# A change to a kernel

A Trainium2 kernel in Tile. Each change is traced through the code before it is run; then its result is given, and at the end why.

## The inputs

From the reference program:

~~~python
kernel_name = 'mk_flamingo_gated_d2_seqx_r4_1784e0'
~~~

The reference program's inputs, by name, type and shape:

~~~text
x: float32 [4, 512, 512]
itok_BxS_13_99985: int32 [4, 512]
ctx_2048: float32 [4, 512, 512]
g_xattn: float32 [2]
g_ffn: float32 [2]
L0_ffn_w_gate: float32 [2048, 512]
L0_ffn_w_up: float32 [2048, 512]
L0_ffn_w_down: float32 [512, 2048]
L1_xattn_gamma: float32 []
L1_ffn_gate_w: float32 [512, 64]
L1_ffn_bias: float32 [64]
L1_ffn_w_gate: float32 [64, 512, 192]
L1_ffn_w_up: float32 [64, 512, 192]
L1_ffn_w_down: float32 [64, 192, 512]
L1_ffn_ws_gate: float32 [512, 192]
L1_ffn_ws_up: float32 [512, 192]
L1_ffn_ws_down: float32 [192, 512]
~~~

## The kernel

This version passes the check below. Parts that the changes do not touch are left out, as marked.

~~~python
from collections import deque
from contextlib import ExitStack
import concourse.bass as bass
import concourse.tile as tile
from concourse import mybir
from concourse._compat import with_exitstack
from concourse.masks import make_identity, make_upper_triangular
F32 = mybir.dt.float32
BF16 = mybir.dt.bfloat16
F8 = mybir.dt.float8e4
I32 = mybir.dt.int32
AF = mybir.ActivationFunctionType
ALU = mybir.AluOpType
AX = mybir.AxisListType
PSUM = bass.MemoryType.PSUM
DRAM = bass.MemoryType.DRAM
P = 128
B, S, D = 4, 512, 512
T = B * S
NT = T // P
KC = D // P
EPS = 1e-5
NE0 = 4
PER_EXPERT = 25000 // NE0
NS = NT + NE0 - 1
FI = 2048
BLK = 32
EXP_MASK = 0x7F800000
HD = S // 8
E, TOPK, F, GRP = 64, 6, 192, 8
FH = F // 2
KGRP = 4
ROUTE_SCALE = 2.5
CAP = 2 * (512 * TOPK // E)
TP = T + CAP
BIG = 3.0e38
# ... lines 37 to 58 left out
):
    nc = tc.nc
    PE, ACT, DVE, POOL = (getattr(mybir.EngineType, e) for e in ("PE", "Activation", "DVE", "Pool"))
    keep = ctx.enter_context(tc.tile_pool(name="keep", bufs=1))
    small = ctx.enter_context(tc.tile_pool(name="small", bufs=4))
    dram = ctx.enter_context(tc.tile_pool(name="dram", bufs=1, space=DRAM))
    x_rows = dram.tile([T + P, D], F32, name="x_rows")
    h_rows = dram.tile([TP, D + E], F32, name="h_rows")
    more_rows = dram.tile([TP, D], F32, name="more_rows")
    taken = dram.tile([1 + CAP * E + T * TOPK, 1], I32, name="taken")
    def iota(name, shape, pattern, base=0, channel=0, dtype=F32, pool=keep):
        t = pool.tile(shape, dtype, name=name)
        nc.gpsimd.iota(t, pattern=pattern, base=base, channel_multiplier=channel, allow_small_or_imprecise_dtypes=True)
        return t
    tid_i = keep.tile([NT, P], I32, name="tid_i")
    nc.sync.dma_start(tid_i, tok)
    gains = keep.tile([P, 5], F32, name="gains")
# ... lines 76 to 78 left out
    ident = keep.tile([P, P], F32, name="ident")
    make_identity(nc, ident)
    before = keep.tile([P, P], F32, name="before")
    make_upper_triangular(nc, before, val=1.0, diag=False)
    ones = keep.tile([P, P], F32, name="ones")
    nc.vector.memset(ones, 1.0)
    ident_bf = keep.tile([P, P], BF16, name="ident_bf")
# ... lines 86 to 90 left out
    def after(ins, others):
        for other in others:
            tc.add_manual_dep(
                ins.ins, other.ins.name, mybir.DependencyInfo(mybir.DependencyClass.Sync, mybir.DependencyReason.DATA),
                reason="what the table holds",
            )
    def put(table, to, what, by):
        ins = nc.gpsimd.indirect_dma_start(
            out=table[:, :], out_offset=bass.IndirectOffsetOnAxis(ap=to, axis=0), in_=what, in_offset=None
        )
        for other in by[1:]:
            tc.declare_no_dep(ins.ins, other.ins, reason="rows of their own")
        after(ins, by[:1])
        by.append(ins)
    def newton(a, scale=None, small=small):
        n = a.shape[1]
        y = small.tile([P, n], F32, name="ln_y", tag=f"ln_y{n}")
        nc.vector.tensor_scalar(y.bitcast(I32), a.bitcast(I32), 1, None, ALU.logical_shift_right)
        nc.vector.tensor_scalar(y.bitcast(I32), y.bitcast(I32), -1.0, float(0x5F3759DF), ALU.mult, ALU.add)
        t = small.tile([P, n], F32, name="ln_t", tag=f"ln_t{n}")
# ... lines 111 to 117 left out
    def row_sums(pool, rows, sums, i):
        for k, f in enumerate((AF.Identity, AF.Square)):
            waste = pool.tile([P, D], F32, name="waste", bufs=1)
            nc.scalar.activation(waste, rows, f, bias=rows[:, 0:1], scale=-1.0, accum_out=sums[:, k, i : i + 1])
    def row_factors(small, sums, tiles):
        n = len(tiles)
        mean = small.tile([P, 2, n], F32, name="ln_mean", tag=f"ln_mean{n}")
        nc.vector.tensor_scalar(mean, sums, 1.0 / D, None, ALU.mult)
        a = small.tile([P, n], F32, name="ln_a", tag=f"ln_a{n}")
        nc.vector.scalar_tensor_tensor(a, mean[:, 0, :], -1.0, mean[:, 0, :], ALU.mult, ALU.mult)
        nc.vector.scalar_tensor_tensor(a, a, EPS, mean[:, 1, :], ALU.add, ALU.add)
        y = newton(a, small=small)
        shift = small.tile([P, n], F32, name="ln_shift", tag=f"ln_shift{n}")
        for i, rows in enumerate(tiles):
            nc.vector.scalar_tensor_tensor(
                shift[:, i : i + 1], mean[:, 0, i : i + 1], rows[:, 0:1], y[:, i : i + 1], ALU.subtract, ALU.mult
            )
        return [(y[:, i : i + 1], shift[:, i : i + 1]) for i in range(n)]
    def normalized(dst, rows, stats):
        scale, shift = stats
        nc.scalar.activation(dst, rows, AF.Identity, bias=shift, scale=scale)
    context_pool = tc.tile_pool(name="c_pool", bufs=1)
    cT = context_pool.__enter__().tile([P, B * KC, S], F32, name="cT")
    mx_pool = tc.tile_pool(name="mx_pool", bufs=1)
    mxp = mx_pool.__enter__()
    wgT = mxp.tile([P, KC, FI], BF16, name="wgT")
    wuT = mxp.tile([P, KC, FI], BF16, name="wuT")
    wdT = mxp.tile([P, FI // P, D], BF16, name="wdT")
    with (
        tc.tile_pool(name="l0", bufs=2) as wp,
        tc.tile_pool(name="mxw", bufs=2) as qp,
        tc.tile_pool(name="l0_few", bufs=4) as few,
        tc.tile_pool(name="c_rows", bufs=2) as cp,
        tc.tile_pool(name="ps_t", bufs=4, space=PSUM) as ps_t,
        tc.tile_pool(name="ps_m", bufs=4, space=PSUM) as ps_m,
        tc.manual_schedule(engines={PE, ACT, DVE, POOL}),
    ):
        def rows_of(w, wT, rb):
            src = qp.tile([P, 2, D], F32, name="w_src", bufs=4)
            nc.sync.dma_start(src, w[bass.ts(rb, 2 * P), :].rearrange("(j p) d -> p j d", p=P))
            def turn(q):
                q = q.rearrange("p (j d) -> p j d", j=2)
                for k in range(0, KC, 2):
                    ps = ps_t.tile([P, 2, 2, P], BF16, name="w_ps", tag="t")
                    for i in range(2):
                        for j in range(2):
                            nc.tensor.transpose(ps[:, i, j, :], q[:, j, bass.ts(k + i, P)], ident_bf)
                    nc.scalar.copy(wT[:, k : k + 2, bass.ts(rb, 2 * P)], ps.rearrange("p i j q -> p i (j q)"))
            return src.rearrange("p j d -> p (j d)"), turn
        def half_row_of_down(ob, half):
            n = FI // 2
            src = qp.tile([P, n], F32, name="w_src", bufs=4)
            nc.sync.dma_start(src, w_down[bass.ts(ob, P), bass.ts(half, n)])
            def turn(q):
                for c in range(0, n // P, 4):
                    ps = ps_t.tile([P, 4, P], BF16, name="w_ps", tag="t")
                    for i in range(4):
                        nc.tensor.transpose(ps[:, i, :], q[:, bass.ts(c + i, P)], ident_bf)
                    at = half * (n // P) + c
                    nc.scalar.copy(wdT[:, at : at + 4, bass.ts(ob, P)], ps)
            return src, turn
        blocks = [(rows_of, (w, wT, rb)) for rb in range(FI // (2 * P)) for w, wT in ((w_gate, wgT), (w_up, wuT))]
        blocks += [(half_row_of_down, (ob, half)) for ob in range(KC) for half in range(2)]
        sources, rounded = deque(), deque()
        def fetch_weights(n):
            for _ in range(n):
                if left:
                    f, args = left.popleft()
                    sources.append(f(*args))
        def quantize():
            n = 2 * D
            nb = n // BLK
            magic = 1.5 * 2.0 ** (23 - 1)
            while sources:
                src, turn = sources.popleft()
                s3 = src.rearrange("p (k b) -> p k b", b=BLK)
                top = qp.tile([P, nb], F32, name="mx_top")
                nc.vector.tensor_reduce(top, s3, AX.X, ALU.max, apply_absolute_value=True)
                yield 1.21
                nc.vector.tensor_scalar(top.bitcast(I32), top.bitcast(I32), EXP_MASK, None, ALU.bitwise_and)
                inv = qp.tile([P, nb], F32, name="mx_inv")
                nc.vector.tensor_scalar(inv.bitcast(I32), top.bitcast(I32), -1.0, float(254 << 23), ALU.mult, ALU.add)
                wide = qp.tile([P, n], BF16, name="mx_wide")
                nc.scalar.copy(wide.rearrange("p (k b) -> p k b", b=BLK), top.unsqueeze(2).to_broadcast([P, nb, BLK]))
                yield 0.36
                nc.vector.tensor_tensor(s3, s3, inv.unsqueeze(2).to_broadcast([P, nb, BLK]), ALU.mult)
                yield 1.22
                e = qp.tile([P, n], F32, name="mx_e", bufs=1)
                nc.vector.tensor_scalar(e.bitcast(I32), src.bitcast(I32), EXP_MASK, None, ALU.bitwise_and)
                yield 0.69
                nc.vector.tensor_scalar(e, e, 0.25, None, ALU.max)
                yield 0.69
                nc.vector.scalar_tensor_tensor(src, e, magic, src, ALU.mult, ALU.add)
                yield 1.22
                q = qp.tile([P, n], BF16, name="w_q", bufs=3)
                nc.vector.scalar_tensor_tensor(q, e, -magic, src, ALU.mult, ALU.add)
                fetch_weights(1)
                yield 1.22
                nc.vector.tensor_scalar(q, q, 1.5, -1.5, ALU.min, ALU.max)
                yield 0.5
                nc.vector.tensor_mul(q, q, wide)
                rounded.append((turn, q))
                yield 0.69
        left = deque(blocks)
        weights = quantize()
        def some_weights(us):
            while us > 0:
                took = next(weights, None)
                if took is None:
                    return
                us -= took
        def turn_weights():
            if rounded:
                turn, q = rounded.popleft()
                turn(q)
        def turn_context(b):
            c_sb = c_rows.popleft()
            for k in range(KC):
                ps = ps_t.tile([P, D], F32, name="cT_ps", tag="t")
                for s in range(4):
                    nc.tensor.transpose(ps[:, bass.ts(s, P)], c_sb[:, s, bass.ts(k, P)], ident)
                nc.scalar.copy(cT[:, b * KC + k, :], ps)
        zeros = cp.tile([P, D + E], F32, name="zeros", bufs=1)
        nc.vector.memset(zeros, 0.0)
        with tc.tile_pool(name="route0", bufs=1) as rp:
            fetch_weights(1)
            c_rows = deque()
            for b in range(B):
                c_sb = cp.tile([P, 4, D], F32, name="c_sb")
                nc.sync.dma_start(c_sb, cx[bass.ts(b, S), :].rearrange("(j p) d -> p j d", p=P))
                c_rows.append(c_sb)
                if b == 1:
                    fetch_weights(3)
            nc.sync.dma_start(x_rows[:T, :], x[:, :])
            nc.sync.dma_start(x_rows[T:, :], zeros[:, :D])
            nc.sync.dma_start(h_rows[T:TP, :], zeros[:CAP, :])
            nc.sync.dma_start(out[T:TP, :], zeros[:CAP, :D])
            for j in range(NT):
                nc.sync.dma_start(more_rows[bass.ts(j, P), :], zeros[:, :D])
            nc.sync.dma_start(more_rows[T:TP, :], zeros[:CAP, :D])
            taken_by = [nc.sync.dma_start(taken[1 : CAP * E + 1, :].rearrange("(s e) o -> s (e o)", e=E), unused)]
            th = keep.tile([P, 4], F32, name="th")
# ... lines 260 to 267 left out
            eid = rp.tile([NT, P], F32, name="eid")
            hit = rp.tile([NT, P], F32, name="hit")
            tid = rp.tile([NT, P], F32, name="tid")
# ... lines 271 to 275 left out
            eT_ps = ps_t.tile([P, D], F32, name="eT_ps", tag="t")
            nc.tensor.transpose(eT_ps[:, :NT], eid, ident[:NT, :NT])
            hot = rp.tile([P, NT, NE0], F32, name="hot")
# ... lines 279 to 283 left out
            rank_ps = ps_m.tile([P, NT, NE0], F32, name="rank_ps", tag="m")
            nc.tensor.matmul(rank_ps.rearrange("p j e -> p (j e)"), before, hot2, start=True, stop=True)
            tot_ps = ps_m.tile([P, NT, NE0], F32, name="tot_ps", tag="m")
# ... lines 287 to 289 left out
            scan = [rp.tile([P, NT, NE0], F32, name=f"scan{i}") for i in range(2)]
# ... lines 291 to 298 left out
            need_i = rp.tile([P, NE0], I32, name="need_i")
            nc.vector.tensor_scalar(need_i, incl[:, NT - 1, :], float(P - 1), None, ALU.add)
            nc.vector.tensor_scalar(need_i, need_i, 7, None, ALU.logical_shift_right)
            need = rp.tile([P, NE0], F32, name="need")
            nc.vector.tensor_copy(need, need_i)
            first = rp.tile([P, NE0], F32, name="first")
# ... lines 305 to 307 left out
            pos = rp.tile([P, NT, NE0], F32, name="pos")
# ... lines 309 to 314 left out
            place = rp.tile([P, NT], I32, name="place")
            place_f = rp.tile([P, NT], F32, name="place_f")
            nc.vector.tensor_reduce(place_f, pos, AX.X, ALU.add)
            nc.vector.tensor_copy(place, place_f)
            row_i = rp.tile([P, NT], I32, name="row_i")
            nc.vector.tensor_scalar(row_i, place, P - 1, None, ALU.bitwise_and)
            tile_i = rp.tile([P, NT], I32, name="tile_i")
            nc.vector.tensor_scalar(tile_i, place, 7, None, ALU.logical_shift_right)
            hot_tile = rp.tile([P, 2, NT, NS], BF16, name="hot_tile")
# ... lines 324 to 329 left out
            hot_row = rp.tile([P, NT, P], BF16, name="hot_row")
# ... lines 331 to 337 left out
            at_ps = ps_m.tile([P, 2, NS], F32, name="at_ps", tag="m")
            for j in range(NT):
                nc.tensor.matmul(at_ps, hot_row[:, j, :], hot_tile[:, :, j, :], start=j == 0, stop=j == NT - 1)
            own = rp.tile([1, NS], F32, name="own")
            own1 = rp.tile([1, NS], F32, name="own1")
# ... lines 343 to 346 left out
            owner = keep.tile([1, NS], I32, name="owner")
            nc.vector.tensor_scalar(owner, own, float(KC), None, ALU.mult)
            at = rp.tile([P, 2, NS], F32, name="at")
            nc.vector.tensor_copy(at, at_ps)
            number = rp.tile([P, NS], F32, name="number")
            nc.vector.scalar_tensor_tensor(number, at[:, 1, :], float(P), at[:, 0, :], ALU.mult, ALU.add)
            pad = rp.tile([P, NS], F32, name="pad")
            nc.vector.scalar_tensor_tensor(pad, at[:, 1, :], 0.0, pad_no, ALU.is_equal, ALU.mult)
            to_row = keep.tile([P, NS], I32, name="to_row")
            nc.vector.scalar_tensor_tensor(to_row, number, float(-P), pad, ALU.add, ALU.add)
            from_row = keep.tile([P, NS], I32, name="from_row")
            nc.vector.tensor_scalar(from_row, to_row, float(T - 1), None, ALU.min)
        tg_x0, tg_x1, tg_f0, tg_f1 = (th[:, i : i + 1] for i in range(4))
        factors = keep.tile([P, 4], F32, name="factors")
# ... lines 361 to 365 left out
        stages = [{} for _ in range(NS)]
        XS = 11
        def take(i):
            xs = wp.tile([P, D], F32, name="xs", bufs=XS)
            nc.gpsimd.indirect_dma_start(
                out=xs[:, :],
                out_offset=None,
                in_=x[:, :],
                in_offset=bass.IndirectOffsetOnAxis(ap=from_row[:, i : i + 1], axis=0),
            )
            stages[i]["x"] = xs
        def normal(i):
            h = wp.tile([P, D], F32, name="h")
            normalized(h, stages[i].pop("x"), stages[i].pop("stats"))
            stages[i]["h"] = h
        def turned(i, what, name):
            a = stages[i].pop(what)
            ps = ps_t.tile([P, KC, P], F32, name="l0_ps", tag="t")
            for k in range(KC):
                nc.tensor.transpose(ps[:, k, :], a[:, bass.ts(k, P)], ident)
            aT = wp.tile([P, KC, P], F32, name=name)
            nc.scalar.copy(aT, ps)
            stages[i][name] = aT
        def times_context(i, what, name):
# ... lines 390 to 396 left out
            ps = ps_m.tile([P, D], F32, name="l0_mm", tag="m")
# ... lines 398 to 402 left out
        def squashed(i):
            s = wp.tile([P, D], F32, name="s")
            nc.scalar.activation(s, stages[i]["z"], AF.Silu)
            stages[i]["s"] = s
        def gated(i):
            s = stages[i]["s"]
            nc.vector.tensor_mul(s, s, stages[i].pop("z"))
        def add_rows(i):
            y_sb = wp.tile([P, D], F32, name="y_sb")
            nc.scalar.mul(y_sb, stages[i].pop("y"), tg_x0)
            nc.gpsimd.indirect_dma_start(
                out=x_rows[:, :],
                out_offset=bass.IndirectOffsetOnAxis(ap=to_row[:, i : i + 1], axis=0),
                in_=y_sb[:, :],
                in_offset=None,
                compute_op=ALU.add,
            )
        groups = [[0], [1, 2], [3, 4, 5, 6], [7, 8, 9, 10], [11, 12, 13, 14], [15, 16, 17, 18]]
        group_of = {i: g for g in groups for i in g}
        def sums_of(i):
            if i < NS:
                g = group_of[i]
                if i == g[0]:
                    stages[i]["sums"] = few.tile([P, 2, len(g)], F32, name="ln_sums", tag=f"ln_sums{len(g)}")
                row_sums(wp, stages[i]["x"], stages[g[0]]["sums"], i - g[0])
        def factors_from(i):
            if i < NS and group_of[i][0] == i:
                g = group_of[i]
                for j, s in zip(g, row_factors(few, stages[i].pop("sums"), [stages[j]["x"] for j in g])):
                    stages[j]["stats"] = s
# ... lines 433 to 447 left out
        for i in range(-2, NS):
            if i >= 0:
                turned(i, "s", "sT")
            if i + 2 < NS:
                turned(i + 2, "h", "hT")
            waiting = len(rounded)
            if waiting:
                turn_weights()
# ... lines 456 to 468 left out
            if i >= 0:
                add_rows(i)
                if i + XS < NS:
                    take(i + XS)
            sums_of(i + 7)
            some_weights(3.6)
            factors_from(i + 4)
        while rounded or sources:
            some_weights(8.0)
            turn_weights()
    with (
        tc.tile_pool(name="ffn", bufs=2) as fp,
        tc.tile_pool(name="ffn_few", bufs=4) as few,
        tc.tile_pool(name="ps_g", bufs=4, space=PSUM) as ps_g,
        tc.tile_pool(name="ps_a", bufs=2, space=PSUM) as ps_a,
        tc.tile_pool(name="ps_h", bufs=1, space=PSUM) as ps_h,
        tc.tile_pool(name="ps_y", bufs=1, space=PSUM) as ps_y,
        tc.manual_schedule(engines={PE, ACT, DVE, POOL}),
    ):
        stages = [{} for _ in range(NT)]
        def load(j):
            xt = fp.tile([P, D], F32, name="xt", bufs=9)
            nc.sync.dma_start(xt, x_rows[bass.ts(j, P), :])
            stages[j]["x"] = xt
        def block_scales(j, what, n):
            nb = n // BLK
            src = stages[j][what]
            s3 = src.rearrange("p (k b) -> p k b", b=BLK)
            top = fp.tile([P, nb], F32, name="mx_top", tag=f"mx_top{nb}")
            nc.vector.tensor_reduce(top, s3, AX.X, ALU.max, apply_absolute_value=True)
            nc.vector.tensor_scalar(top.bitcast(I32), top.bitcast(I32), EXP_MASK, None, ALU.bitwise_and)
            inv = fp.tile([P, nb], F32, name="mx_inv", tag=f"mx_inv{nb}")
            nc.vector.tensor_scalar(inv.bitcast(I32), top.bitcast(I32), -1.0, float(250 << 23), ALU.mult, ALU.add)
            wide = fp.tile([P, n], BF16, name="mx_wide", tag=f"mx_wide{n}")
            nc.scalar.copy(wide.rearrange("p (k b) -> p k b", b=BLK), top.unsqueeze(2).to_broadcast([P, nb, BLK]))
            stages[j]["mx", what] = inv, wide
        def block_round(j, what, n):
            nb = n // BLK
            src = stages[j].pop(what)
            inv, wide = stages[j].pop(("mx", what))
            q = fp.tile([P, n], F8, name="mx_q", tag=f"mx_q{n}", bufs=1)
            nc.vector.tensor_tensor(
                q.rearrange("p (k b) -> p k b", b=BLK), src.rearrange("p (k b) -> p k b", b=BLK),
                inv.unsqueeze(2).to_broadcast([P, nb, BLK]), ALU.mult, saturate=False,
            )
            most = 7.5 / 64.0
            c = fp.tile([P, n], BF16, name="mx_c", tag=f"mx_c{n}")
            nc.vector.tensor_scalar(c, q, most, -most, ALU.min, ALU.max)
            nc.vector.tensor_tensor(c, c, wide, ALU.mult)
            stages[j]["q", what] = c
        def normal(j):
            h = fp.tile([P, D], F32, name="h")
            normalized(h, stages[j].pop("x"), stages[j].pop("stats"))
            stages[j]["h"] = h
        def turned(j, what, n, pool, dst, at):
            q = stages[j].pop(("q", what))
            ps = pool.tile([P, n // P, P], BF16, name="q_ps", tag=f"q_ps{n}")
            for c in range(n // P):
                nc.tensor.transpose(ps[:, c, :], q[:, bass.ts(c, P)], ident_bf)
            nc.scalar.copy(dst[:, at : at + n // P, :], ps)
        def turned_rows(j):
            hT = fp.tile([P, KC, P], BF16, name="hT")
            turned(j, "h", D, ps_h, hT, 0)
            stages[j]["hT"] = hT
        def turned_hidden(j, half):
            if half == 0:
                stages[j]["iT"] = fp.tile([P, FI // P, P], BF16, name="iT")
            n = FI // 2
            turned(j, ("a", half), n, ps_a, stages[j]["iT"], half * (n // P))
        def gate_up(j, c):
            hT = stages[j]["hT"]
            got = []
            for wT in (wgT, wuT):
                ps = ps_g.tile([P, 512], F32, name="gu", tag="g")
                for k in range(KC):
                    nc.tensor.matmul(ps, hT[:, k, :], wT[:, k, bass.ts(c, 512)], start=k == 0, stop=k == KC - 1)
                got.append(ps)
            stages[j]["gu", c] = got
        def silu(j, c):
            half = c // 2
            if c % 2 == 0:
                stages[j]["a", half] = fp.tile([P, FI // 2], F32, name="inter")
            part = stages[j]["a", half][:, bass.ts(c % 2, 512)]
            nc.scalar.activation(part, stages[j]["gu", c][0], AF.Silu, scale=16.0)
        def times_up(j, c):
            part = stages[j]["a", c // 2][:, bass.ts(c % 2, 512)]
            nc.vector.tensor_mul(part, part, stages[j].pop(("gu", c))[1])
        def down(j):
            iT = stages[j].pop("iT")
            y = ps_y.tile([P, D], F32, name="y")
            for c in range(FI // P):
                nc.tensor.matmul(y, iT[:, c, :], wdT[:, c, :], start=c == 0, stop=c == FI // P - 1)
            stages[j]["y"] = y
        def add_rows(j):
            y_sb = fp.tile([P, D], F32, name="y_sb")
            nc.scalar.mul(y_sb, stages[j].pop("y"), tg_f0_256)
            nc.gpsimd.dma_start(x_rows[bass.ts(j, P), :], y_sb, accum_op=ALU.add)
        groups = [[0], [1, 2, 3], [4, 5, 6, 7], [8, 9, 10, 11], [12, 13, 14, 15]]
        group_of = {j: g for g in groups for j in g}
        def sums_of(j):
            if j < NT:
                g = group_of[j]
                if j == g[0]:
                    stages[j]["sums"] = few.tile([P, 2, len(g)], F32, name="ln_sums", tag=f"ln_sums{len(g)}")
                row_sums(fp, stages[j]["x"], stages[g[0]]["sums"], j - g[0])
        def factors_from(j):
            if j < NT and group_of[j][0] == j:
                g = group_of[j]
                for t, s in zip(g, row_factors(few, stages[j].pop("sums"), [stages[t]["x"] for t in g])):
                    stages[t]["stats"] = s
        half_n = FI // 2
        for j in range(8):
            load(j)
        sums_of(0)
        factors_from(0)
        normal(0)
        for j in range(1, 4):
            sums_of(j)
        block_scales(0, "h", D)
        block_round(0, "h", D)
        factors_from(1)
        normal(1)
        turned_rows(0)
        gate_up(0, 0)
        silu(0, 0)
        gate_up(0, 1)
        silu(0, 1)
        for j in range(4, 6):
            sums_of(j)
        for j in range(NT):
            more = j + 1 < NT
            if j:
                turned_hidden(j - 1, 1)
            times_up(j, 0)
            times_up(j, 1)
            gate_up(j, 2)
            silu(j, 2)
            block_scales(j, ("a", 0), half_n)
            block_round(j, ("a", 0), half_n)
            gate_up(j, 3)
            silu(j, 3)
            if j:
                down(j - 1)
            if j + 8 < NT:
                load(j + 8)
            sums_of(j + 6)
            if j + 2 < NT:
                normal(j + 2)
            if more:
                block_scales(j + 1, "h", D)
                block_round(j + 1, "h", D)
            if j:
                add_rows(j - 1)
            if more:
                turned_rows(j + 1)
            turned_hidden(j, 0)
            if more:
                gate_up(j + 1, 0)
                silu(j + 1, 0)
            times_up(j, 2)
            times_up(j, 3)
            block_scales(j, ("a", 1), half_n)
            if more:
                gate_up(j + 1, 1)
                silu(j + 1, 1)
            block_round(j, ("a", 1), half_n)
            factors_from(j + 3)
        turned_hidden(NT - 1, 1)
# ... lines 637 to 639 left out
    ew = ctx.enter_context(tc.tile_pool(name="ew", bufs=8, side="right"))
    loaded = {}
    def load_expert(e, ew):
        gu = ew.tile([P, 2, KC, F], F32, name="e_gu", tag="e_gu")
        nc.sync.dma_start(gu[:, 0, :, :], e_gate[e].rearrange("(p k) f -> p k f", k=KC))
        nc.sync.dma_start(gu[:, 1, :, :], e_up[e].rearrange("(p k) f -> p k f", k=KC))
        dn = ew.tile([FH, 2, D], F32, name="e_dn")
        nc.sync.dma_start(dn, e_down[e].rearrange("(p c) d -> p c d", c=2))
        loaded[e] = gu, dn, ew
    moe = ctx.enter_context(tc.tile_pool(name="moe", bufs=1, side="right"))
    shared_a = moe.tile([P, NT, F], F32, name="shared_a")
    shared_dn = moe.tile([FH, 2, D], F32, name="shared_dn")
    bias_sb = moe.tile([P, E], F32, name="bias_sb")
    counts = [moe.tile([P, E], F32, name=f"count{i}") for i in range(2)]
    at_pool = tc.tile_pool(name="at", bufs=2)
    tp = at_pool.__enter__()
    with (
        tc.tile_pool(name="rt", bufs=2, side="right") as ap,
        tc.tile_pool(name="ps_s", bufs=2, space=PSUM) as ps_s,
        tc.tile_pool(name="ps_u", bufs=2, space=PSUM) as ps_t,
        tc.tile_pool(name="ps_o", bufs=2, space=PSUM) as ps_m,
        tc.manual_schedule(engines={PE, ACT, DVE}),
    ):
        tiles = [{} for _ in range(NT)]
        first_w = ap.tile([P, KC, E + 2 * F], F32, name="first_w", bufs=1)
        def fetch(j):
            c = tp.tile([P, D], F32, name="c_tile", bufs=3)
            nc.sync.dma_start(c, cx[bass.ts(j, P), :])
            tiles[j]["c"] = c
        def fetch_rows(j):
            xt = ap.tile([P, D], F32, name="x_tile", bufs=6)
            nc.sync.dma_start(xt, x_rows[bass.ts(j, P), :])
            tiles[j]["x"] = xt
        def spread_of(mv, j):
            st = small.tile([P, 6], F32, name="st")
            nc.vector.bn_stats(st, tiles[j]["x"])
            nc.vector.bn_aggr(mv, st)
        groups = [[0, 1], [2, 3], [4, 5, 6, 7], [8, 9, 10, 11], [12, 13, 14, 15]]
        group_of = {j: g for g in groups for j in g}
        def query_moments(j):
            g = group_of[j]
            n = len(g)
            if j == g[0]:
                tiles[j]["mv"] = small.tile([P, n, 2], F32, name="mv", tag=f"mv{n}")
# ... lines 684 to 687 left out
            a = small.tile([P, n], F32, name="ln_a", tag=f"ln_a{n}")
            nc.vector.tensor_scalar(a, mv[:, :, 1], EPS, None, ALU.add)
            y = newton(a, 1.0 / HD**0.5)
            shift = small.tile([P, n], F32, name="q_shift", tag=f"q_shift{n}")
# ... lines 692 to 694 left out
        def query(j):
            q = tp.tile([P, D], F32, name="q")
            normalized(q, tiles[j]["x"], tiles[j].pop("first"))
            tiles[j].update(
                q=q,
                pT=[tp.tile([P, KC, D], F32, name=f"pT{h}", bufs=1) for h in range(2)],
                sums=tp.tile([P, KC, 2], F32, name="sums"),
            )
        def scores(j, i):
            t = tiles[j]
            s = ps_s.tile([P, 2, D], F32, name="at_s")
            for h in range(2):
                rows = bass.ts(h, HD)
                nc.tensor.matmul(s[:, h, :], t["q"][rows, bass.ts(i, P)], t["c"][rows, :], start=True, stop=True)
            t["s", i] = s
        def highest(j, i):
            low = small.tile([P, 2], F32, name="low")
            nc.vector.tensor_reduce(low, tiles[j]["s", i], AX.X, ALU.max, negate=True)
            tiles[j]["low", i] = low
        def weights(j, i):
            t = tiles[j]
            s, low = t.pop(("s", i)), t.pop(("low", i))
            p = tp.tile([P, 2, D], F32, name="p", bufs=3)
            for h in range(2):
                nc.scalar.activation(
                    p[:, h, :], s[:, h, :], AF.Exp, bias=low[:, h : h + 1], accum_out=t["sums"][:, i, h : h + 1]
                )
            t["p", i] = p
        def turned(j, i):
            p = tiles[j].pop(("p", i))
            for h in range(2):
                ps = ps_t.tile([P, KC, P], F32, name="p_ps", tag="t")
                for k in range(KC):
                    nc.tensor.transpose(ps[:, k, :], p[:, h, bass.ts(k, P)], ident)
                nc.scalar.copy(tiles[j]["pT"][h][:, :, bass.ts(i, P)], ps)
        def over_sums(j):
            over = tp.tile([P, KC, 2], F32, name="over")
            nc.vector.reciprocal(over, tiles[j].pop("sums"))
            tiles[j]["over"] = over
        def spread_sums(j):
            over = tiles[j].pop("over")
            ps = ps_m.tile([P, KC, P], F32, name="over_ps", tag="m")
            for i in range(KC):
                for h in range(2):
                    nc.tensor.matmul(
                        ps[bass.ts(h, HD), i, :], over[:, i, h : h + 1].to_broadcast([P, HD]), ident,
                        start=True, stop=True,
                    )
            r = ap.tile([P, D], F32, name="r")
            nc.scalar.mul(r, ps.rearrange("p i n -> p (i n)"), tg_at)
            tiles[j]["r"] = r
        def bank(among, n, name):
            if among:
                return ps_m.tile([P, n], F32, name=name, tag="m")
            return ps_s.tile([P, 2, D], F32, name="at_s")[:, 0, :n]
        def values(j):
            pT = tiles[j].pop("pT")
            o = bank(j < NT - 1, D, "at_o")
            for k in range(KC):
                for h in range(2):
                    nc.tensor.matmul(
                        o[bass.ts(h, HD), :], cT[:, j // 4 * KC + k, bass.ds((j % 4) * P + h * HD, HD)], pT[h][:, k, :],
                        start=k == 0, stop=k == KC - 1,
                    )
            tiles[j]["o"] = o
        def weighted(j):
            r = tiles[j]["r"]
            nc.vector.tensor_mul(r, tiles[j].pop("o"), r)
        def attended(j):
# ... lines 764 to 766 left out
            mv = small.tile([P, 2], F32, name="r_mv")
            spread_of(mv, j)
            a = small.tile([P, 1], F32, name="r_a")
            nc.vector.tensor_scalar(a, mv[:, 1:2], EPS, None, ALU.add)
            y = small.tile([P, 1], F32, name="r_y")
# ... lines 772 to 774 left out
            t = small.tile([P, 1], F32, name="r_t")
# ... lines 776 to 781 left out
        def row(j):
            hw = ap.tile([P, D + E], F32, name="hw")
            m, r = tiles[j].pop("second")
            nc.vector.tensor_scalar(
                hw[:, :D].rearrange("q (k p) -> q p k", p=P), tiles[j].pop("x").rearrange("q (p k) -> q p k", k=KC),
                m, r, ALU.subtract, ALU.mult,
            )
            tiles[j]["hw"] = hw
        def turned_row(j):
            ps = ps_t.tile([P, KC, P], F32, name="h_ps", tag="t")
            for k in range(KC):
                nc.tensor.transpose(ps[:, k, :], tiles[j]["hw"][:, bass.ts(k, P)], ident)
            hT = ap.tile([P, KC, P], F32, name="hT", bufs=1)
            nc.scalar.copy(hT, ps)
            tiles[j]["hT"] = hT
        def first_layer(j):
            hT = tiles[j].pop("hT")
            ps = bank(j < NT - 2, E + 2 * F, "first_ps")
            for k in range(KC):
                nc.tensor.matmul(ps, hT[:, k, :], first_w[:, k, :], start=k == 0, stop=k == KC - 1)
            tiles[j]["first_ps"] = ps
        def squashed(j):
            ps = tiles[j]["first_ps"]
            score = ap.tile([P, E], F32, name="score")
            nc.scalar.activation(score, ps[:, :E], AF.Exp, scale=-1.0)
            nc.scalar.activation(shared_a[:, j, :], ps[:, E : E + F], AF.Tanh, scale=0.5)
            tiles[j]["score"] = score
        def shared_hidden(j):
            ps, a = tiles[j].pop("first_ps"), shared_a[:, j, :]
            nc.vector.scalar_tensor_tensor(a, a, 1.0, ps[:, E : E + F], ALU.add, ALU.mult)
            nc.vector.tensor_mul(a, a, ps[:, E + F :])
        def groups_of(j):
# ... lines 814 to 816 left out
            by = ap.tile([P, E], F32, name="by")
            nc.vector.tensor_add(by, score, bias_sb)
            best = ap.tile([P, GRP, 8], F32, name="best")
            for g in range(GRP):
                nc.vector.max(best[:, g, :], by[:, bass.ts(g, E // GRP)])
            grp = ap.tile([P, GRP + 8 - KGRP], F32, name="grp")
            nc.vector.memset(grp[:, GRP:], -BIG)
            nc.vector.tensor_add(grp[:, :GRP], best[:, :, 0], best[:, :, 1])
            top = ap.tile([P, 8], F32, name="top")
# ... lines 826 to 828 left out
            ok = ap.tile([P, GRP], F32, name="ok")
            nc.vector.tensor_scalar(ok, grp[:, :GRP], BIG, None, ALU.is_equal)
            not_ok = ap.tile([P, GRP], F32, name="not_ok")
            nc.vector.tensor_scalar(not_ok, ok, 1.0, BIG / 2, ALU.subtract, ALU.mult)
            tiles[j].update(by=by, ok=ok, not_ok=not_ok)
        def experts_of(j):
            t = tiles[j]
            by, ok, not_ok = t.pop("by"), t.pop("ok"), t.pop("not_ok")
            cand = ap.tile([P, E + 8 - TOPK], F32, name="cand")
# ... lines 838 to 842 left out
            top = ap.tile([P, 8], F32, name="top")
# ... lines 844 to 846 left out
            chosen = ap.tile([P, E], F32, name="chosen", bufs=3)
            nc.vector.tensor_scalar(chosen, cand[:, :E], BIG, None, ALU.is_equal)
            total = small.tile([P, 1], F32, name="total")
# ... lines 850 to 853 left out
        def counted(j):
            chosen = tiles[j]["chosen"]
            pool, tag = (ps_m, "m") if j < NT - 3 else (ps_t, "t")
            at_ps = pool.tile([P, E], F32, name="at_ps", tag=tag)
            nc.tensor.matmul(at_ps, before, chosen, start=True, stop=j == 0)
            if j > 0:
                nc.tensor.matmul(at_ps, ones, counts[j % 2], start=False, stop=True)
            tiles[j]["at"] = at_ps
        def kept(j):
            t = tiles[j]
            hw, chosen = t.pop("hw"), t["chosen"]
            w = hw[:, D:]
            nc.gpsimd.tensor_scalar(w, w, t.pop("total"), w_gain, ALU.mult, ALU.mult)
            (nc.sync if j < NT - 2 else nc.scalar).dma_start(h_rows[bass.ts(j, P), :], hw)
            if j == 0:
                nc.gpsimd.tensor_copy(counts[1], chosen)
            elif j < NT - 1:
                nc.gpsimd.tensor_add(counts[(j + 1) % 2], counts[j % 2], chosen)
        def slots(j):
            at_ps, chosen = tiles[j].pop("at"), tiles[j].pop("chosen")
            fits = ap.tile([P, E], F32, name="fits")
            nc.vector.scalar_tensor_tensor(fits, at_ps, float(CAP), chosen, ALU.is_lt, ALU.mult)
            place = ap.tile([P, E], F32, name="place")
            nc.vector.scalar_tensor_tensor(place, at_ps, float(E), expert_no, ALU.mult, ALU.add)
            nc.vector.tensor_mul(place, place, fits)
            to = ap.tile([P, 8], F32, name="to")
            nc.vector.max(to, place)
            none = ap.tile([P, TOPK], F32, name="none")
            nc.vector.scalar_tensor_tensor(none, to[:, :TOPK], 0.0, spare[:, j, :], ALU.is_equal, ALU.mult)
            to_i = ap.tile([P, TOPK], I32, name="to_i")
            nc.vector.tensor_add(to_i, none, to[:, :TOPK])
            tiles[j]["to"] = to_i
        def noted(j, which):
            for i in which:
                put(taken, tiles[j]["to"][:, i : i + 1], token_no[:, j : j + 1], taken_by)
# ... lines 889 to 902 left out
        def do(f, t, *args):
            if 0 <= t < NT:
                f(t, *args)
# ... lines 906 to 956 left out
        ew2 = ctx.enter_context(tc.tile_pool(name="ew2", bufs=6))
# ... lines 958 to 985 left out
    with (
        tc.tile_pool(name="ex", bufs=2) as xp,
        tc.tile_pool(name="ew3", bufs=1, side="right") as ew3,
        tc.tile_pool(name="ps_g", bufs=3, space=PSUM) as ps_t,
        tc.tile_pool(name="ps_e", bufs=5, space=PSUM) as ps_m,
    ):
        idx = xp.tile([CAP, E], I32, name="idx", bufs=1)
        after(nc.scalar.dma_start(idx, taken[1 : CAP * E + 1, :].rearrange("(s e) o -> s (e o)", e=E)), taken_by)
        tables = out, more_rows
        LAST = 3
        gathered = {}
        def gather(e):
            g = xp.tile([CAP, D + E], F32, name="xg", bufs=6)
            nc.gpsimd.indirect_dma_start(
                out=g[:, :],
                out_offset=None,
                in_=h_rows[:, :],
                in_offset=bass.IndirectOffsetOnAxis(ap=idx[:, e : e + 1], axis=0),
            )
            gathered[e] = g
        def turn(e):
            g = gathered.pop(e)
            ps = ps_t.tile([P, KC, CAP], F32, name="g_ps", tag="t")
            for k in range(KC):
                nc.tensor.transpose(ps[:, k, :], g[:, bass.ts(k, P)], ident[:CAP, :CAP])
            gT = xp.tile([P, KC, CAP], F32, name="gT", bufs=3)
            nc.vector.tensor_copy(gT, ps)
            return g, gT
        def hidden(e, g, gT):
            gu = loaded[e][0]
            ps = ps_m.tile([CAP, 2, F], F32, name="gu_ps", tag="m")
            for k in range(KC):
                nc.tensor.matmul(ps, gT[:, k, :], gu[:, :, k, :], start=k == 0, stop=k == KC - 1)
            s = xp.tile([CAP, F], F32, name="s")
            nc.scalar.activation(s, ps[:, 0, :], AF.Silu)
            a = xp.tile([CAP, F], F32, name="a")
# ... lines 1022 to 1026 left out
        def turn_hidden(a):
            ps = ps_t.tile([FH, 2, CAP], F32, name="ea_ps", tag="t")
            for c in range(2):
                nc.tensor.transpose(ps[:, c, :], a[:, bass.ts(c, FH)], ident[:CAP, :CAP])
            aT = xp.tile([FH, 2, CAP], F32, name="eaT")
            nc.vector.tensor_copy(aT, ps)
            return aT
        def finish(e, aT):
            _, dn, held = loaded.pop(e)
            y = ps_m.tile([CAP, D], F32, name="e_y", tag="m")
            for c in range(2):
                nc.tensor.matmul(y, aT[:, c, :], dn[:, c, :], start=c == 0, stop=c == 1)
            o = xp.tile([CAP, D], F32, name="e_o", bufs=4)
# ... lines 1040 to 1050 left out
        AHEAD = 6
# ... lines 1052 to 1055 left out
        turned = {0: turn(0), 1: turn(1)}
        acts = {0: hidden(0, *turned.pop(0))}
        for e in range(E):
# ... lines 1059 to 1066 left out
            if e == E - LAST:
                rest = []
                for held in (ew, ew, ew, ew, ew2, ew2):
                    rest.append(held.tile([P, 3, D], F32, name="rest", tag="e_gu"))
                for j in range(NT):
                    nc.sync.dma_start(rest[j // 3][:, j % 3, :], more_rows[bass.ts(j, P), :])
        def turn_shared(j):
            ps = ps_t.tile([FH, 2, P], F32, name="a_ps", tag="t")
            for c in range(2):
                nc.tensor.transpose(ps[:, c, :], shared_a[:, j, bass.ts(c, FH)], ident)
            aT = xp.tile([FH, 2, P], F32, name="aT")
            nc.scalar.copy(aT, ps)
            return aT
        aT = turn_shared(0)
        for j in range(NT):
            y = ps_m.tile([P, D], F32, name="sh_y", tag="m")
# ... lines 1083 to 1088 left out
_INS = ['x', 'itok_BxS_13_99985', 'ctx_2048', 'g_xattn', 'g_ffn', 'L0_ffn_w_gate', 'L0_ffn_w_up', 'L0_ffn_w_down',
        'L1_xattn_gamma', 'L1_ffn_gate_w', 'L1_ffn_bias', 'L1_ffn_w_gate', 'L1_ffn_w_up', 'L1_ffn_w_down',
        'L1_ffn_ws_gate', 'L1_ffn_ws_up', 'L1_ffn_ws_down']
_SHAPES = {'x': (T, D), 'itok_BxS_13_99985': (NT, P), 'ctx_2048': (T, D), 'L1_xattn_gamma': (1,)}
def kernel(**inputs):
# ... lines 1094 to 1100 left out
    for name in _INS:
# ... lines 1102 to 1104 left out
        args.append(nc.dram_tensor(f"in_{name}_dram", a.shape, _mybir.dt.from_np(a.dtype), kind="ExternalInput").ap())
    args.append(nc.dram_tensor("out_0_dram", (TP, D), _mybir.dt.float32, kind="ExternalOutput").ap())
# ... lines 1107 to 1111 left out
~~~

## The check

Each version is built for the chip and then run in the instruction-level simulator with its race detector on. The run must end, and the outputs must be finite and agree with the reference within bounds. A version can fail by a data race, a semaphore race, a deadlock, NaN or inf, wrong values, a read of memory that it has not written, or a refusal by the build. The simulator fills memory that was never written with NaN and refuses most reads of bytes that still belong to an earlier tile. Tile gives a tile its slot at its first write; tiles of one tag take their slots in the order in which the code first writes them, while other ready work may be reordered; a deadlock over slots is found when the kernel is built. The race detector takes semaphore waits and drains, with what follows from them, as order. Queue order serves between TensorE's matmuls and transposes, except in the row-tile case below; on another engine it does not order a compute instruction's write after an earlier compute instruction's read, whatever the distance. It also counts as data races, when nothing orders them, two engines on one PSUM bank and 32-partition quadrant, reads included; two matmuls from different row tiles of one tiling mode into one bank and quadrant; and two Pool instructions in which different Q7 cores both read or both write the same 16 partitions, the cores being counted from each operand's start partition. A wait on an engine's compute instruction covers its earlier compute instructions. Most reads of SBUF or PSUM bytes last written under another tensor's name are refused, padding included.

## Change 1, to the kernel above

~~~diff
--- before.py
+++ after.py
@@ -153,31 +153,28 @@
         tc.manual_schedule(engines={PE, ACT, DVE, POOL}),
     ):
         def rows_of(w, wT, rb):
-            src = qp.tile([P, 2, D], F32, name="w_src", bufs=4)
-            nc.sync.dma_start(src, w[bass.ts(rb, 2 * P), :].rearrange("(j p) d -> p j d", p=P))
-            def turn(q):
-                q = q.rearrange("p (j d) -> p j d", j=2)
-                for k in range(0, KC, 2):
-                    ps = ps_t.tile([P, 2, 2, P], BF16, name="w_ps", tag="t")
-                    for i in range(2):
-                        for j in range(2):
-                            nc.tensor.transpose(ps[:, i, j, :], q[:, j, bass.ts(k + i, P)], ident_bf)
-                    nc.scalar.copy(wT[:, k : k + 2, bass.ts(rb, 2 * P)], ps.rearrange("p i j q -> p i (j q)"))
+            src = qp.tile([P, 4, D], F32, name="w_src", bufs=3)
+            nc.sync.dma_start(src, w[bass.ts(rb, 4 * P), :].rearrange("(j p) d -> p j d", p=P))
+            def turn(q, part):
+                q = q.rearrange("p (j d) -> p j d", j=4)
+                ps = ps_t.tile([P, 2, 4, P], BF16, name="w_ps", tag="t")
+                k = 2 * part
+                for i in range(2):
+                    for j in range(4):
+                        nc.tensor.transpose(ps[:, i, j, :], q[:, j, bass.ts(k + i, P)], ident_bf)
+                nc.scalar.copy(wT[:, k : k + 2, bass.ts(rb, 4 * P)], ps.rearrange("p i j q -> p i (j q)"))
             return src.rearrange("p j d -> p (j d)"), turn
-        def half_row_of_down(ob, half):
-            n = FI // 2
-            src = qp.tile([P, n], F32, name="w_src", bufs=4)
-            nc.sync.dma_start(src, w_down[bass.ts(ob, P), bass.ts(half, n)])
-            def turn(q):
-                for c in range(0, n // P, 4):
-                    ps = ps_t.tile([P, 4, P], BF16, name="w_ps", tag="t")
-                    for i in range(4):
-                        nc.tensor.transpose(ps[:, i, :], q[:, bass.ts(c + i, P)], ident_bf)
-                    at = half * (n // P) + c
-                    nc.scalar.copy(wdT[:, at : at + 4, bass.ts(ob, P)], ps)
+        def row_of_down(ob):
+            src = qp.tile([P, FI], F32, name="w_src", bufs=3)
+            nc.sync.dma_start(src, w_down[bass.ts(ob, P), :])
+            def turn(q, part):
+                ps = ps_t.tile([P, 8, P], BF16, name="w_ps", tag="t")
+                for i in range(8):
+                    nc.tensor.transpose(ps[:, i, :], q[:, bass.ts(8 * part + i, P)], ident_bf)
+                nc.scalar.copy(wdT[:, bass.ts(part, 8), bass.ts(ob, P)], ps)
             return src, turn
-        blocks = [(rows_of, (w, wT, rb)) for rb in range(FI // (2 * P)) for w, wT in ((w_gate, wgT), (w_up, wuT))]
-        blocks += [(half_row_of_down, (ob, half)) for ob in range(KC) for half in range(2)]
+        blocks = [(rows_of, (w, wT, rb)) for rb in range(FI // (4 * P)) for w, wT in ((w_gate, wgT), (w_up, wuT))]
+        blocks += [(row_of_down, (ob,)) for ob in range(KC)]
         sources, rounded = deque(), deque()
         def fetch_weights(n):
             for _ in range(n):
@@ -185,7 +182,7 @@
                     f, args = left.popleft()
                     sources.append(f(*args))
         def quantize():
-            n = 2 * D
+            n = 4 * D
             nb = n // BLK
             magic = 1.5 * 2.0 ** (23 - 1)
             while sources:
@@ -193,43 +190,46 @@
                 s3 = src.rearrange("p (k b) -> p k b", b=BLK)
                 top = qp.tile([P, nb], F32, name="mx_top")
                 nc.vector.tensor_reduce(top, s3, AX.X, ALU.max, apply_absolute_value=True)
-                yield 1.21
+                yield 2.3
                 nc.vector.tensor_scalar(top.bitcast(I32), top.bitcast(I32), EXP_MASK, None, ALU.bitwise_and)
                 inv = qp.tile([P, nb], F32, name="mx_inv")
                 nc.vector.tensor_scalar(inv.bitcast(I32), top.bitcast(I32), -1.0, float(254 << 23), ALU.mult, ALU.add)
-                wide = qp.tile([P, n], BF16, name="mx_wide")
+                wide = qp.tile([P, n], BF16, name="mx_wide", bufs=1)
                 nc.scalar.copy(wide.rearrange("p (k b) -> p k b", b=BLK), top.unsqueeze(2).to_broadcast([P, nb, BLK]))
-                yield 0.36
+                yield 0.4
                 nc.vector.tensor_tensor(s3, s3, inv.unsqueeze(2).to_broadcast([P, nb, BLK]), ALU.mult)
-                yield 1.22
+                yield 2.3
                 e = qp.tile([P, n], F32, name="mx_e", bufs=1)
                 nc.vector.tensor_scalar(e.bitcast(I32), src.bitcast(I32), EXP_MASK, None, ALU.bitwise_and)
-                yield 0.69
+                yield 1.25
                 nc.vector.tensor_scalar(e, e, 0.25, None, ALU.max)
-                yield 0.69
+                yield 1.25
                 nc.vector.scalar_tensor_tensor(src, e, magic, src, ALU.mult, ALU.add)
-                yield 1.22
-                q = qp.tile([P, n], BF16, name="w_q", bufs=3)
+                yield 2.3
+                q = qp.tile([P, n], BF16, name="w_q")
                 nc.vector.scalar_tensor_tensor(q, e, -magic, src, ALU.mult, ALU.add)
                 fetch_weights(1)
-                yield 1.22
+                yield 2.3
                 nc.vector.tensor_scalar(q, q, 1.5, -1.5, ALU.min, ALU.max)
-                yield 0.5
+                yield 0.7
                 nc.vector.tensor_mul(q, q, wide)
-                rounded.append((turn, q))
-                yield 0.69
+                rounded.extend([(turn, q, 0), (turn, q, 1)])
+                yield 1.25
         left = deque(blocks)
         weights = quantize()
+        credit, ended = [0.0], []
         def some_weights(us):
-            while us > 0:
+            credit[0] += us
+            while credit[0] > 0:
                 took = next(weights, None)
                 if took is None:
+                    ended.append(True)
                     return
-                us -= took
+                credit[0] -= took
         def turn_weights():
             if rounded:
-                turn, q = rounded.popleft()
-                turn(q)
+                turn, q, part = rounded.popleft()
+                turn(q, part)
         def turn_context(b):
             c_sb = c_rows.popleft()
             for k in range(KC):
@@ -247,7 +247,7 @@
                 nc.sync.dma_start(c_sb, cx[bass.ts(b, S), :].rearrange("(j p) d -> p j d", p=P))
                 c_rows.append(c_sb)
                 if b == 1:
-                    fetch_weights(3)
+                    fetch_weights(2)
             nc.sync.dma_start(x_rows[:T, :], x[:, :])
             nc.sync.dma_start(x_rows[T:, :], zeros[:, :D])
             nc.sync.dma_start(h_rows[T:TP, :], zeros[:CAP, :])
@@ -473,8 +473,9 @@
             sums_of(i + 7)
             some_weights(3.6)
             factors_from(i + 4)
-        while rounded or sources:
-            some_weights(8.0)
+        while rounded or not ended:
+            some_weights(16.0)
+            turn_weights()
             turn_weights()
     with (
         tc.tile_pool(name="ffn", bufs=2) as fp,
@@ -530,11 +531,16 @@
             hT = fp.tile([P, KC, P], BF16, name="hT")
             turned(j, "h", D, ps_h, hT, 0)
             stages[j]["hT"] = hT
-        def turned_hidden(j, half):
-            if half == 0:
-                stages[j]["iT"] = fp.tile([P, FI // P, P], BF16, name="iT")
-            n = FI // 2
-            turned(j, ("a", half), n, ps_a, stages[j]["iT"], half * (n // P))
+        def turned_hidden(j):
+            iT = fp.tile([P, FI // P, P], BF16, name="iT")
+            q = stages[j].pop(("q", "a"))
+            n = FI // P // 2
+            for half in range(2):
+                ps = ps_a.tile([P, n, P], BF16, name="q_ps", tag="q_ps")
+                for c in range(n):
+                    nc.tensor.transpose(ps[:, c, :], q[:, bass.ts(half * n + c, P)], ident_bf)
+                nc.scalar.copy(iT[:, bass.ts(half, n), :], ps)
+            stages[j]["iT"] = iT
         def gate_up(j, c):
             hT = stages[j]["hT"]
             got = []
@@ -545,13 +551,12 @@
                 got.append(ps)
             stages[j]["gu", c] = got
         def silu(j, c):
-            half = c // 2
-            if c % 2 == 0:
-                stages[j]["a", half] = fp.tile([P, FI // 2], F32, name="inter")
-            part = stages[j]["a", half][:, bass.ts(c % 2, 512)]
+            if c == 0:
+                stages[j]["a"] = fp.tile([P, FI], F32, name="inter")
+            part = stages[j]["a"][:, bass.ts(c, 512)]
             nc.scalar.activation(part, stages[j]["gu", c][0], AF.Silu, scale=16.0)
         def times_up(j, c):
-            part = stages[j]["a", c // 2][:, bass.ts(c % 2, 512)]
+            part = stages[j]["a"][:, bass.ts(c, 512)]
             nc.vector.tensor_mul(part, part, stages[j].pop(("gu", c))[1])
         def down(j):
             iT = stages[j].pop("iT")
@@ -576,7 +581,6 @@
                 g = group_of[j]
                 for t, s in zip(g, row_factors(few, stages[j].pop("sums"), [stages[t]["x"] for t in g])):
                     stages[t]["stats"] = s
-        half_n = FI // 2
         for j in range(8):
             load(j)
         sums_of(0)
@@ -593,47 +597,50 @@
         silu(0, 0)
         gate_up(0, 1)
         silu(0, 1)
+        times_up(0, 0)
+        gate_up(0, 2)
+        silu(0, 2)
+        times_up(0, 1)
+        gate_up(0, 3)
+        silu(0, 3)
         for j in range(4, 6):
             sums_of(j)
+        block_scales(1, "h", D)
+        block_round(1, "h", D)
+        turned_rows(1)
         for j in range(NT):
+            times_up(j, 2)
+            times_up(j, 3)
+            block_scales(j, "a", FI)
             more = j + 1 < NT
-            if j:
-                turned_hidden(j - 1, 1)
-            times_up(j, 0)
-            times_up(j, 1)
-            gate_up(j, 2)
-            silu(j, 2)
-            block_scales(j, ("a", 0), half_n)
-            block_round(j, ("a", 0), half_n)
-            gate_up(j, 3)
-            silu(j, 3)
+            if more:
+                gate_up(j + 1, 0)
+                silu(j + 1, 0)
+                gate_up(j + 1, 1)
+                silu(j + 1, 1)
             if j:
                 down(j - 1)
+            block_round(j, "a", FI)
             if j + 8 < NT:
                 load(j + 8)
-            sums_of(j + 6)
             if j + 2 < NT:
                 normal(j + 2)
-            if more:
-                block_scales(j + 1, "h", D)
-                block_round(j + 1, "h", D)
+            sums_of(j + 6)
             if j:
                 add_rows(j - 1)
             if more:
-                turned_rows(j + 1)
-            turned_hidden(j, 0)
-            if more:
-                gate_up(j + 1, 0)
-                silu(j + 1, 0)
-            times_up(j, 2)
-            times_up(j, 3)
-            block_scales(j, ("a", 1), half_n)
-            if more:
-                gate_up(j + 1, 1)
-                silu(j + 1, 1)
-            block_round(j, ("a", 1), half_n)
+                times_up(j + 1, 0)
+                times_up(j + 1, 1)
+                gate_up(j + 1, 2)
+                silu(j + 1, 2)
+                gate_up(j + 1, 3)
+                silu(j + 1, 3)
+            turned_hidden(j)
+            if j + 2 < NT:
+                block_scales(j + 2, "h", D)
+                block_round(j + 2, "h", D)
+                turned_rows(j + 2)
             factors_from(j + 3)
-        turned_hidden(NT - 1, 1)
         down(NT - 1)
         add_rows(NT - 1)
     mx_pool.__exit__(None, None, None)
~~~

### Trace

1. Hunks in order.
   - `rows_of`: `w_src` becomes [P,4,D] F32, 3 buffers. `turn(q, part)` fills one `ps_t` tile [P,2,4,P] BF16 and copies it into `wT`.
   - `row_of_down` replaces the half rows: [P,FI] source, [P,8,P] BF16 PSUM, writes `wdT`.
   - `blocks`: 8 + 4 = 12 instead of 24.
   - `quantize`: n = 2048, nb = 64; `mx_wide` 1 buffer, `mx_e` 8 KiB, `w_q` 2 buffers; two entries per block go into `rounded`.
   - `some_weights`: carried `credit`, list `ended`. `turn_weights` passes `part`.
   - First fetches: 1 + 2. Tail loop: 16.0 and two turns.
   - FFN: `turned_hidden(j)` does both halves through `ps_a` tag `q_ps`; `inter` is [P,FI]; the key is "a"; prologue and main loop are reordered; the trailing `turned_hidden` is gone.

2. Shapes of the weight turn. `rb` runs over 0..3, so the rows are 0..2047. For part 1, k = 2 and the columns are `ts(2,P)`, `ts(3,P)`. The destination `wT[:, 2:4, ts(rb,512)]` is 2×512, matching `p i (j q)`. The PSUM tile holds 1024 BF16 values, 2048 bytes: one bank. Each transpose writes 128 two-byte elements, an even count on a 4-byte boundary, so the pairing of two-byte transpose writes that the Trainium skill's PSUM page describes puts each at its own address. For down, part 1 takes columns 8..15 and `ts(1,8)` of `wdT`; ob 0..3 fills D. Every byte of the three weights is written once.

3. Does the third-to-fourth source reuse close? Three sources are fetched at the start. In block 0, `fetch_weights(1)` comes after `scalar_tensor_tensor(q, e, -magic, src, ...)`, the last reader of source 0. The fourth DMA takes that slot behind that reader. Middle trip: one out, one in. At block 9 `left` is empty and sources 10 and 11 remain; `while sources` ends after 12. Closed.

4. Does the tail loop end, and does it drop work? `ended` grows only when `next` returns None, which is after block 11 has extended `rounded`. The loop then runs until `rounded` is empty. Leftover credit has no further use. All 24 halves are turned before the next pool opens.

5. Can `w_q` with two buffers lock up? q of block n+2 needs both halves of block n turned. One block costs 2.3+0.4+2.3+1.25+1.25+2.3+2.3+0.7+1.25 = 14.05, and q is first written at 9.8. Two full blocks plus 9.8 give 37.9 of work before a third q; formerly 3×7.8+5.39 = 28.8 before a fourth. A half-turn retires 7.03 of work against 7.8 before, and overshoot is now carried rather than given away, so production is slower per call. Part of the main loop (lines 456 to 468) is left out, so further turns and budgets there are not known. The printed parts show no trip that exceeds the room.

6. Tail loop for the same question. Suppose `rounded` holds both halves of n and n+1 and the generator stands just before q of n+2. A budget of 16 emits q(n+2) and much of block n+3, and then two turns. DVE stalls at q(n+2) until PE reads q(n). Those transposes depend on finished data and two of the four `ps_t` slots, not on the ACT copies queued behind wide(n+3). PE therefore frees q(n), DVE goes on, and ACT gets wide(n+3). The next pair does the same for q(n+1). No cycle there.

7. `mx_wide` with one buffer: the ACT copy of block n+1 waits for `tensor_mul(q, q, wide)` of block n, earlier in the code. `mx_e` was already single. Closed by order of code.

8. SBUF in the first phase. Printed large parts: `cT` 32768; weights 49152; `xs` 22528; h, hT, sT, s, y_sb 20480; waste 2048; c_rows 16384+2304; mxw 24576+512+512+4096+8192+8192 = 46080. The sum is 191744 against about 208 KiB usable. About 21 KB is left for keep, small, few and route0, whose largest printed tiles are `hot_row` 4096 and `hot_tile` 1216, with keep mostly in 512-byte pieces. Several iota tiles and `times_context` are left out, so the total cannot be formed. The printed lines stay below the limit, with little margin.

9. FFN space. inter 16384, wide 8192+2048, c 8192+2048, q 2048+512, iT 8192, xt 18432, the rest about 16 KB, on top of 81920: well inside. PSUM stays 4+2+1+1 = 8 banks; `q_ps` is 8×128×2 = 2048 bytes.

10. `ps_g` slots. Prologue: gate_up(0,0) and (0,1) fill four. `times_up(0,0)` frees a pair before gate_up(0,2), and `times_up(0,1)` before gate_up(0,3). Trip j: `times_up(j,2)` and `times_up(j,3)` precede gate_up(j+1,0) and (j+1,1); `times_up(j+1,0)` and `(j+1,1)` precede (j+1,2) and (j+1,3). Each reused slot has its readers earlier in the code. At j = 15 the `more` branches are skipped, and gate_up(15,2) and (15,3) were issued at j = 14. Closed.

11. Is hT ready and kept? hT(0) and hT(1) come before the loop. Trip 0 uses hT(1) for all four gate_up calls, then `turned_rows(2)` reuses hT(0)'s slot, whose readers lie before the loop. Trip 13 makes hT(15), used in trip 14. `h` has two slots: h(2) replaces h(0), already rounded.

12. Statistics. `normal(2)` and `normal(3)` use factors_from(1), with sums 1..3 before it. `factors_from(4)` at the end of trip 1 needs sums 4, 5 (prologue), 6 (trip 0) and 7 (trip 1). `normal(4)` is in trip 2. For 8..11: sums in trips 2..5, factors at the end of trip 5, normal(8) in trip 6. For 12..15: end of trip 9, used in trip 10. `normal` before `sums_of(j+6)` pops another tile's "x".

13. `inter`: slot j is last read in `block_round(j)`; inter(j+2) is first written in trip j+1, after it. iT(j) reuses iT(j-2), read by `down(j-2)` in trip j-1. `down(j-1)` reads the iT made at the end of trip j-1; the final `down(15)` reads that of trip 15. `xt`: load(j+8) reuses tile j-1, normalized in an earlier trip or the prologue. `add_rows(j)` writes `x_rows` long after load(j). Keys ("mx","a") and ("q","a") match on both sides.

14. Weighing. No operand rule, unread byte or changed value was found; block size 32 and the rounding constants stay. The remaining risks are SBUF in the first phase, then a lock over the two `w_q` slots in the main loop, neither shown by the printed lines. The riskiest new access is the write of q over a buffer that needs two turns; it is held by the wait on PE's transposes of that buffer, which steps 5 and 6 find reachable. The forecast is a pass.

Verdict before the run: it passes the check (chance of passing: 72 in 100).

### Result

The version passed the check. It also gave the right result on a Trainium2 chip.

## Why change 1 passed

A near version read memory that it had not written, or went out of bounds:

~~~text
RuntimeError: Attempt to read data for sbuf tensor wdT_107 (id: 19) accessed memory that's partially uninitialized
~~~

From that version to this one:

~~~diff
--- before.py
+++ after.py
@@ -218,5 +218,5 @@
         left = deque(blocks)
         weights = quantize()
-        credit = [0.0]
+        credit, ended = [0.0], []
         def some_weights(us):
             credit[0] += us
@@ -224,4 +224,5 @@
                 took = next(weights, None)
                 if took is None:
+                    ended.append(True)
                     return
                 credit[0] -= took
@@ -473,6 +474,7 @@
             some_weights(3.6)
             factors_from(i + 4)
-        while rounded or sources:
-            some_weights(8.0)
+        while rounded or not ended:
+            some_weights(16.0)
+            turn_weights()
             turn_weights()
     with (
~~~

The weakest place is the end of the weight queue. `src, turn = sources.popleft()` empties `sources` when the last block begins, while `rounded.extend([(turn, q, 0), (turn, q, 1)])` comes 12.8 of that block's 14.05 units later. In between, both deques can be empty with work still inside the generator.

The near version's `while rounded or sources:` can stop there, and the last block's `turn` is then never emitted. The last blocks are `row_of_down`, so columns of `wdT` stay unwritten and `down` reads them. The message names `wdT_107` as "partially uninitialized"; that the last block is the missing part is likely, since the message does not name it.

This version holds because `ended.append(True)` runs only when `next(weights, None)` returns None, after the last extend, and `while rounded or not ended:` then also drains both halves. The larger budget and the second turn match a block of 14.05 with two parts, but alone they would not make the old test sound.

In the kernel before, the same test stood with a block of 7.8 against a budget of 8.0; the test alone did not make it safe there either, and the printed lines do not show where the generator stood when the loop began. The rule comes from the code, the symptom from the message.

The trace in hindsight. The forecast was right. Step 4 decided it: `ended` grows after block 11 has extended `rounded`, and the loop runs on until that is empty. It does not spell out why testing `sources` would fail, but it closes the very place where the near version broke. The recounted sums hold: 14.05 and 9.8 for a block, 37.9 against 28.8, 46080 for the weight pool, 191744 in all. Step 5 rests partly on left-out main-loop lines, and step 8 on left-out tiles; the pass settles both doubts, the `w_q` lock and the SBUF space, since the kernel was built and ran.

To carry over. When a generator feeds queues and its blocks grow past the budget of one drain call, check that the drain loop tests the generator's end: an empty source queue can still leave a block in progress.
